# A change to a kernel

A Trainium2 kernel in Tile for eight cores. Each change is traced through the code before it is run; then its result is given, and at the end why.

## The inputs

From the reference program:

~~~python
kernel_name = 'mk_prb_d1_jaxref_r2_f980ef'
~~~

The reference program's inputs, by name, type and shape, before any split over the cores:

~~~text
L0_attn_x: bfloat16 [4, 2048, 512]
L0_attn_W_in: bfloat16 [2048, 512]
L0_attn_conv_w: bfloat16 [1024, 1, 4]
L0_attn_conv_b: bfloat16 [1024]
L0_attn_W_B: bfloat16 [64, 1024]
L0_attn_W_C: bfloat16 [1024, 64]
L0_attn_D_param: bfloat16 [1024]
L0_attn_W_out: bfloat16 [512, 1024]
L0_attn_ln_gamma: bfloat16 [512]
L0_attn_ln_beta: bfloat16 [512]
L0_ffn_gate_w: bfloat16 [8, 512]
L0_ffn_ln_gamma: bfloat16 [512]
L0_ffn_ln_beta: bfloat16 [512]
L0_ffn_fc1s: bfloat16 [8, 2048, 512]
L0_ffn_b1s: bfloat16 [8, 2048]
L0_ffn_fc2s: bfloat16 [8, 512, 2048]
L0_ffn_b2s: bfloat16 [8, 512]
~~~

## The kernel

This version passes the check below.

~~~python
import numpy as np
import ml_dtypes
import concourse.bass as bass
import concourse.tile as tile
from concourse.libnrt import PhysicalAddress, get_dma_mask_from_physical, logical_to_physical_core_id
from concourse import mybir
F32 = mybir.dt.float32
BF16 = mybir.dt.bfloat16
I32 = mybir.dt.int32
U32 = mybir.dt.uint32
ALU = mybir.AluOpType
ACTF = mybir.ActivationFunctionType
AXES = ("core_a", "core_b", "hbm")
GROUP = [list(range(8))]
def input_shard_spec():
    return {
        "L0_ffn_fc1s": (AXES, None, None),
        "L0_ffn_b1s": (AXES, None),
        "L0_ffn_fc2s": (AXES, None, None),
        "L0_ffn_b2s": (AXES, None),
    }
def kernel(tc, ins, outs):
    nc = tc.nc
    x = ins["L0_attn_x"]
    xf = x[:, :, :].flatten_outer_dims()
    out = outs[0][:, :, :].flatten_outer_dims()
    W_in, W_out = ins["L0_attn_W_in"], ins["L0_attn_W_out"]
    W_B, W_C = ins["L0_attn_W_B"], ins["L0_attn_W_C"]
    pid = nc.partition_id()
    P = 128
    pp = np.arange(P)
    tab = {}
    cols = []
    def add(name, a):
        tab[name] = (sum(c.shape[1] for c in cols), a.shape[1])
        cols.append(a.astype(np.float32))
    add("ones", np.ones((P, P)))
    add("tri", (pp[:, None] < pp[None, :]) * 1.0)
    add("ident", np.eye(P))
    add("G", ((pp[:, None] // 8) == np.arange(16)[None, :]) * 1.0)
    NPASS = 7
    add("kstep", np.stack([(pp // 8 + 1) * 16.0 ** -(i + 1) for i in range(NPASS)], 1))
    add("p64", pp[:, None] * 64)
    add("ip1", pp[:, None] + 1 + 128 * np.arange(8)[None, :])
    add("ccol", np.tile(np.arange(64)[None, :], (P, 1)))
    add("mhalf", np.full((P, 8), -0.5))
    cst_np = np.concatenate(cols, 1)
    cst_d = nc.inline_tensor(cst_np, name="cst_tab")
    iota_d = nc.inline_tensor(np.arange(1024, dtype=np.float32)[None, :], name="iota_tab")
    idb_d = nc.inline_tensor(np.eye(P).astype(ml_dtypes.bfloat16), name="idb_tab")
    dec_d = nc.inline_tensor(
        np.tile((0.95 ** np.arange(1, 1025, dtype=np.float64))[None, :], (64, 1)).astype(np.float32), name="dec_tab")
    odd_d = nc.inline_tensor(
        np.tile((np.arange(8) % 2)[:, None], (1, P)).astype(np.float32), name="odd_tab")
    v_all = nc.dram_tensor("v_all", [8192], F32)
    h_all = nc.dram_tensor("h_all", [8, 64], F32)
    CW = (128,) * 4
    CO = (0, 128, 256, 384)
    dense = [nc.dram_tensor(f"dense{i}", [8192, w], BF16) for i, w in enumerate(CW)]
    from contextlib import ExitStack
    with ExitStack() as ctx:
        cp = ctx.enter_context(tc.sbuf_pool(name="const", bufs=1))
        wp = ctx.enter_context(tc.sbuf_pool(name="work", bufs=2))
        ps_t = ctx.enter_context(tc.psum_pool(name="ps_t", bufs=2))
        ps_m = ctx.enter_context(tc.psum_pool(name="ps_m", bufs=4))
        ps_s = ctx.enter_context(tc.psum_pool(name="ps_s", bufs=2))
        warm = cp.tile([1, 2], F32, name="warm")
        nc.vector.memset(warm[:], 0.0)
        nc.scalar.activation(out=warm[:], in_=warm[:], func=ACTF.Silu)
        xo = cp.tile([P, 8, 512], BF16, name="xo")
        xsrc = xf[bass.ds(pid * 1024, 1024), :].rearrange("(p j) d -> p j d", p=P)
        idb = cp.tile([P, P], BF16, name="idb")
        nc.sync.dma_start(out=idb[:], in_=idb_d[:, :])
        wwk = cp.tile([P, 2048], BF16, name="wwk", tag="m4")
        win = wwk[:, 0:1024].rearrange("p (t d) -> p t d", t=2)
        nc.sync.dma_start(out=win, in_=W_in[bass.ds(pid * 256, 256), :].rearrange("(t p) d -> p t d", p=P))
        gw = cp.tile([8, 512], BF16, name="gw")
        nc.sync.dma_start(out=gw[:], in_=ins["L0_ffn_gate_w"][:, :])
        for h in range(2):
            nc.sync.dma_start(out=xo[:, h * 4:h * 4 + 4, :], in_=xsrc[:, h * 4:h * 4 + 4, :])
        cst = cp.tile([P, cst_np.shape[1]], F32, name="cst")
        nc.sync.dma_start(out=cst[:], in_=cst_d[:, :])
        def C(name):
            a, n = tab[name]
            return cst[:, a:a + n]
        halo = cp.tile([3, 512], BF16, name="halo")
        nc.sync.dma_start(out=halo[:], in_=xf[bass.ds((pid // 2) * 2048 + 1021, 3), :])
        odd = cp.tile([P, 1], F32, name="odd")
        nc.sync.dma_start(out=odd[:], in_=odd_d[bass.ds(pid, 1), :].rearrange("a p -> p a"))
        wO = cp.tile([P, 4, P], BF16, name="wO")
        nc.sync.dma_start(out=wO[:], in_=W_out[:, bass.ds(pid * 128, 128)].rearrange("(t p) c -> p t c", p=P))
        prm = cp.tile([40, P], BF16, name="prm")
        nc.sync.dma_start(out=prm[0:8, :], in_=ins["L0_attn_conv_b"][:].rearrange("(a p) -> a p", p=P))
        nc.sync.dma_start(out=prm[8:16, :], in_=ins["L0_attn_D_param"][:].rearrange("(a p) -> a p", p=P))
        nc.sync.dma_start(out=prm[16:32, :], in_=ins["L0_ffn_b1s"][:, :].rearrange("o (a p) -> (o a) p", p=P))
        nc.sync.dma_start(out=prm[32:36, :], in_=ins["L0_ffn_ln_gamma"][:].rearrange("(a p) -> a p", p=P))
        nc.sync.dma_start(out=prm[36:40, :], in_=ins["L0_ffn_ln_beta"][:].rearrange("(a p) -> a p", p=P))
        cwr = cp.tile([8, P, 4], BF16, name="cwr")
        nc.sync.dma_start(out=cwr[:], in_=ins["L0_attn_conv_w"][:, :, :].rearrange("(a p) o k -> a p (o k)", p=P))
        b2r = cp.tile([P, 512], BF16, name="b2r")
        nc.gpsimd.memset(b2r[:], 0.0)
        nc.sync.dma_start(out=b2r[0:1, :], in_=ins["L0_ffn_b2s"][:, :])
        bcw = cp.tile([P, 4096], BF16, name="bcw", tag="cl3")
        wB = bcw[0:64, 0:1024]
        nc.sync.dma_start(out=wB, in_=W_B[:, :])
        wC = bcw[:, 1024:1536].rearrange("p (t s) -> p t s", s=64)
        nc.sync.dma_start(out=wC, in_=W_C[:, :].rearrange("(t p) s -> p t s", p=P))
        lgb = cp.tile([P, 2, 512], BF16, name="lgb")
        nc.sync.dma_start(out=lgb[:, 0, :], in_=ins["L0_attn_ln_gamma"][:].partition_broadcast(P))
        nc.sync.dma_start(out=lgb[:, 1, :], in_=ins["L0_attn_ln_beta"][:].partition_broadcast(P))
        zero = cp.tile([P, 512], BF16, name="zero")
        nc.gpsimd.memset(zero[:], 0.0)
        onesb = cp.tile([P, P], BF16, name="onesb")
        nc.gpsimd.memset(onesb[:], 0.0)
        nc.gpsimd.memset(onesb[0:1, :], 1.0)
        nc.gpsimd.memset(bcw[64:128, 2048:4096], 0.0)
        eps = cp.tile([P, 1], F32, name="eps")
        nc.gpsimd.memset(eps[:], 1e-5)
        c95 = cp.tile([64, 1], F32, name="c95")
        nc.gpsimd.memset(c95[:], 0.95)
        iota = cp.tile([P, 1024], F32, name="iota")
        nc.sync.dma_start(out=iota[:], in_=iota_d[0, :].partition_broadcast(P))
        winb = wwk[:, 1024:2048].rearrange("p (k e) -> p k e", k=4)
        pt = ps_t.tile([P, 4, 2, P], BF16, tag="pt", name="pt")
        for dt in range(4):
            for t in range(2):
                nc.tensor.transpose(pt[:, dt, t, :], win[:, t, dt * 128:(dt + 1) * 128], idb[:])
        nc.scalar.copy(out=winb, in_=pt[:].rearrange("p k t q -> p k (t q)"))
        wot = cp.tile([P, 512], BF16, name="wot")
        pt = ps_t.tile([P, 4, P], BF16, tag="pt", name="pt")
        for t in range(4):
            nc.tensor.transpose(pt[:, t, :], wO[:, t, :], idb[:])
        nc.scalar.copy(out=wot[:], in_=pt[:].rearrange("p t q -> p (t q)"))
        winT = cp.tile([P, 8, 4, 256], BF16, name="winT", tag="big0")
        with tc.collective(replica_groups=GROUP, shared_outs=[winT[:]], sems=1, stream="w") as cc:
            (recv,) = cc.sems
            inc = cc.remote_dma_broadcast_einops(winT[:], winb, remote_sem=recv, repeat="R p k e -> S p R k e")
            wsend = cc.last_trigger
            cc.wait_inc(recv, inc, acquire=[winT[:]])
        def rstd_of(var_ap, shape, tag):
            r = wp.tile(shape, F32, tag=tag, name=tag)
            nc.vector.tensor_scalar(out=r[:], in0=var_ap, scalar1=1e-5, scalar2=None, op0=ALU.add)
            nc.gpsimd.tensor_tensor(out=r[:], in0=r[:], in1=cst[0:shape[0], tab["mhalf"][0]:tab["mhalf"][0] + shape[1]], op=ALU.pow)
            return r
        with tc.high_priority():
            st = cp.tile([P, 8, 6], F32, name="st")
            mv = cp.tile([P, 8, 2], F32, name="mv")
            for j in range(8):
                nc.vector.bn_stats(out=st[:, j, :], in_=xo[:, j, :])
            for j in range(8):
                nc.vector.bn_aggr(out=mv[:, j, :], in_=st[:, j, :])
            with tc.issue_after(wsend.ins):
                rstd = rstd_of(mv[:, :, 1], [P, 8], "rstd")
            sth = cp.tile([3, 6], F32, name="sth")
            mvh = cp.tile([3, 2], F32, name="mvh")
            nc.vector.bn_stats(out=sth[:], in_=halo[:])
            nc.vector.bn_aggr(out=mvh[:], in_=sth[:])
            with tc.issue_after(wsend.ins):
                rh = rstd_of(mvh[:, 1:2], [3, 1], "rh")
            gT = cp.tile([P, 4, 9], BF16, name="gT")
            nc.vector.memset(gT[:, :, 8:9], 1.0)
            pt = ps_t.tile([P, 4, 8], BF16, tag="pt", name="pt")
            for dt in range(4):
                nc.tensor.transpose(pt[:, dt, :], gw[:, dt * 128:(dt + 1) * 128], idb[0:8, 0:8])
            nc.scalar.copy(out=gT[:, :, 0:8], in_=pt[:])
            gsum = cp.tile([P, 8], F32, name="gsum")
            pg = ps_s.tile([P, 8], F32, tag="ps", name="pg")
            onesbb = cp.tile([P, P], BF16, name="onesbb")
            nc.vector.memset(onesbb[:], 1.0)
            for dt in range(4):
                nc.tensor.matmul(pg[:], lhsT=onesbb[:], rhs=gT[:, dt, 0:8], start=dt == 0, stop=dt == 3)
            nc.scalar.copy(out=gsum[:], in_=pg[:])
            xT = cp.tile([P, 4, 1024], BF16, name="xT", tag="x0")
            for dt in range(4):
                pt = ps_t.tile([P, 8, P], BF16, tag="pt", name="pt")
                for j in range(8):
                    nc.tensor.transpose(pt[:, j, :], xo[:, j, dt * 128:(dt + 1) * 128], idb[:])
                eng = nc.scalar.copy
                eng(out=xT[:, dt, :], in_=pt[:].rearrange("p j q -> p (j q)"))
            psc = ps_s.tile([P, 8, 8], F32, tag="ps", name="psc")
            for j in range(8):
                for dt in range(4):
                    nc.tensor.matmul(psc[:, j, :], lhsT=xT[:, dt, j * 128:(j + 1) * 128], rhs=gT[:, dt, 0:8],
                                     start=dt == 0, stop=dt == 3)
            sc = cp.tile([P, 8, 8], F32, name="sc")
            tmp = cp.tile([P, 8, 8], F32, name="tmp")
            nc.vector.tensor_tensor(out=tmp[:], in0=mv[:, :, 0:1].to_broadcast([P, 8, 8]),
                                    in1=gsum[:].unsqueeze(1).to_broadcast([P, 8, 8]), op=ALU.mult)
            nc.vector.tensor_tensor(out=sc[:], in0=psc[:], in1=tmp[:], op=ALU.subtract)
            nc.vector.tensor_tensor(out=sc[:], in0=sc[:], in1=rstd[:].unsqueeze(2).to_broadcast([P, 8, 8]), op=ALU.mult)
            nc.scalar.activation(out=sc[:], in_=sc[:], func=ACTF.Tanh)
            nc.vector.tensor_scalar(out=sc[:], in0=sc[:], scalar1=1.0, scalar2=0.5, op0=ALU.add, op1=ALU.mult)
            vT = cp.tile([8, 1024], F32, name="vT", tag="t4a")
            for h in range(2):
                pv = ps_s.tile([8, 4, P], F32, tag="ps", name="pv")
                for j in range(4):
                    lpv = nc.tensor.transpose(pv[:, j, :], sc[:, h * 4 + j, :], C("ident"))
                nc.vector.tensor_copy(out=vT[:].rearrange("e (q j) -> e j q", j=8)[:, h * 4:(h + 1) * 4, :], in_=pv[:])
            with tc.collective(replica_groups=GROUP, shared_outs=[v_all[:]], sems=1, stream="v") as cc:
                (recv,) = cc.sems
                inc = cc.remote_dma_broadcast_einops(v_all[:], vT[:], remote_sem=recv, rearrange="R S t -> S (R t)")
                vsend = cc.last_trigger
                cc.wait_inc(recv, inc, acquire=[v_all[:]])
        T = cp.tile([P, 129], F32, name="T")
        vA = T[:, 64:128]
        vB = cp.tile([P, 1024], F32, name="vB", tag="t4b")
        with tc.high_priority():
            nc.vector.tensor_copy(out=T[:, 128:129], in_=C("p64"))
            vld = nc.sync.dma_start(out=vB[:], in_=v_all[:].rearrange("(q t) -> q t", q=8).unsqueeze(0).to_broadcast([16, 8, 1024]))
            vld = nc.sync.dma_start(out=vA, in_=v_all[:].rearrange("(p c) -> p c", p=P))
        f2 = cp.tile([P, 4, 2048], BF16, name="f2", tag="nat0")
        def clear(i):
            dmas = []
            w = CW[i]
            for q in range(4):
                dmas.append(nc.sync.dma_start(
                    out=dense[i][q * 2048:(q + 1) * 2048, :].rearrange("(p r) c -> p (r c)", p=P).rearrange("p (a b) -> p a b", b=512),
                    in_=zero[:].unsqueeze(1).to_broadcast([P, w // 32, 512])))
            return dmas
        f1 = cp.tile([P, 16, 512], BF16, name="f1", tag="nat1")
        with tc.issue_after(vld.ins):
            nc.sync.dma_start(out=f1[:], in_=ins["L0_ffn_fc1s"][0].rearrange("(t p) d -> p t d", p=P))
            nc.sync.dma_start(out=f2[:], in_=ins["L0_ffn_fc2s"][0].rearrange("(t p) f -> p t f", p=P))
            lz = (clear(0) + clear(1))[-1]
        xn = cp.tile([P, 8, 512], BF16, name="xn", tag="xn")
        base = xo
        for j in range(8):
            nc.vector.tensor_scalar(out=xn[:, j, :], in0=xo[:, j, :], scalar1=mv[:, j, 0:1], scalar2=rstd[:, j:j + 1],
                                    op0=ALU.subtract, op1=ALU.mult)
        with tc.issue_after(vsend.ins):
            for j in range(8):
                nc.gpsimd.tensor_tensor(out=base[:, j, :], in0=xn[:, j, :], in1=xo[:, j, :], op=ALU.add)
                nc.gpsimd.tensor_tensor(out=base[:, j, :], in0=base[:, j, :], in1=lgb[:, 1, :], op=ALU.add)
        nc.vector.tensor_scalar(out=rh[:], in0=rh[:], scalar1=odd[0:3, :], scalar2=None, op0=ALU.mult)
        xh = cp.tile([3, 512], BF16, name="xh")
        nc.vector.tensor_scalar(out=xh[:], in0=halo[:], scalar1=mvh[:, 0:1], scalar2=rh[:], op0=ALU.subtract, op1=ALU.mult)
        xnT = cp.tile([P, 4, 1024], BF16, name="xnT", tag="x1")
        xhT = cp.tile([P, 4, 3], BF16, name="xhT")
        with tc.issue_after(lpv.ins):
            for dt in range(4):
                pt = ps_t.tile([P, 8, P], BF16, tag="pt", name="pt")
                for j in range(8):
                    nc.tensor.transpose(pt[:, j, :], xn[:, j, dt * 128:(dt + 1) * 128], idb[:])
                (nc.vector.tensor_copy if dt % 2 else nc.scalar.copy)(out=xnT[:, dt, :].rearrange("p (q j) -> p j q", j=8), in_=pt[:])
            pt = ps_t.tile([P, 4, 4], BF16, tag="pt", name="pt")
            for dt in range(4):
                nc.tensor.transpose(pt[:, dt, 0:3], xh[:, dt * 128:(dt + 1) * 128], idb[0:3, 0:3])
            nc.scalar.copy(out=xhT[:], in_=pt[:, :, 0:3])
        pp_ = cp.tile([P, 40], F32, name="pp")
        pt = ps_t.tile([P, 40], BF16, tag="pt", name="pt")
        nc.tensor.transpose(pt[:], prm[:], idb[0:40, 0:40])
        nc.scalar.copy(out=pp_[:], in_=pt[:])
        cb, Dp, b1, ga, be = pp_[:, 0:8], pp_[:, 8:16], pp_[:, 16:32], pp_[:, 32:36], pp_[:, 36:40]
        cw = cp.tile([P, 4, 8], F32, name="cw")
        pt = ps_t.tile([P, 4, 8], BF16, tag="pt", name="pt")
        for k in range(4):
            nc.tensor.transpose(pt[:, k, :], cwr[:, :, k], idb[0:8, 0:8])
        nc.scalar.copy(out=cw[:], in_=pt[:])
        def transpose_rows(dst, src, t0, n_inner, nt, engs):
            for k in range(n_inner):
                pt = ps_t.tile([P, nt, P], BF16, tag="pt", name="pt")
                for t in range(nt):
                    nc.tensor.transpose(pt[:, t, :], src[:, t0 + t, k * 128:(k + 1) * 128], idb[:])
                eng = engs[k % len(engs)]
                eng(out=dst[:, k, t0 * 128:(t0 + nt) * 128], in_=pt[:].rearrange("p t q -> p (t q)"))
        ACP, VCP = nc.scalar.copy, nc.vector.tensor_copy
        def win_t(row, dt):
            return winT[:, row // 256, dt, row % 256:row % 256 + 128]
        sg = cp.tile([P, 8, 1024], BF16, name="sg", tag="sg")
        xi = cp.tile([P, 8, 1028], BF16, name="xi", tag="xi")
        def project(row, c):
            pm = ps_m.tile([P, 512], F32, tag="pm", name="pm")
            for dt in range(4):
                pmm[0] = nc.tensor.matmul(pm[:], lhsT=win_t(row, dt), rhs=xnT[:, dt, c * 512:(c + 1) * 512], start=dt == 0, stop=dt == 3)
            return pm
        def unit(n):
            et, c = n % 16 // 2, n % 2
            pm = project((0 if n < 16 else 1024) + et * 128, c)
            if n < 16:
                nc.scalar.copy(out=xi[:, et, 4 + c * 512:4 + (c + 1) * 512], in_=pm[:])
            else:
                nc.scalar.activation(out=sg[:, et, c * 512:(c + 1) * 512], in_=pm[:], func=ACTF.Silu)
        last = [lpv]
        todo = iter(range(32))
        def units(k):
            with tc.issue_after(last[0].ins):
                for n in [n for _, n in zip(range(k), todo)]:
                    unit(n)
            last[0] = pmm[0]
        pmm = [None]
        ph = ps_s.tile([P, 8, 4], F32, tag="ps", name="ph")
        for et in range(8):
            for dt in range(4):
                nc.tensor.matmul(ph[:, et, 0:3], lhsT=win_t(et * 128, dt), rhs=xhT[:, dt, :], start=dt == 0, stop=dt == 3)
        nc.scalar.copy(out=xi[:, :, 1:4], in_=ph[:, :, 0:3])
        units(4)
        with tc.high_priority():
            lo = cp.tile([P, 1], F32, name="lo")
            nc.vector.memset(lo[:], 0.0)
            for i in range(NPASS):
                thr = wp.tile([P, 1], F32, name="thr")
                nc.vector.tensor_tensor(out=thr[:], in0=lo[:], in1=C("kstep")[:, i:i + 1], op=ALU.add)
                junk = wp.tile([P, 1024], BF16, name="junk", tag="t2", bufs=4)
                cnt = wp.tile([P, 1], F32, name="cnt")
                nc.vector.tensor_scalar(out=junk[:], in0=vB[:], scalar1=thr[:], scalar2=None, op0=ALU.is_ge, op1=ALU.add,
                                        accum_out=cnt[:])
                gc = wp.tile([P, 16], F32, name="gc")
                nc.vector.tensor_scalar(out=gc[:], in0=C("G"), scalar1=cnt[:], scalar2=None, op0=ALU.mult)
                pc = ps_s.tile([P, 16], F32, tag="ps", name="pc")
                with tc.issue_after(last[0].ins):
                    last[0] = nc.tensor.matmul(pc[:], lhsT=C("ones"), rhs=gc[:], start=True, stop=True)
                units(2)
                jk = wp.tile([P, 16], F32, name="jk")
                jj = wp.tile([P, 1], F32, name="jj")
                nc.vector.tensor_scalar(out=jk[:], in0=pc[:], scalar1=1023.5, scalar2=None, op0=ALU.is_ge, op1=ALU.add,
                                        accum_out=jj[:])
                nc.vector.scalar_tensor_tensor(out=lo[:], in0=jj[:], scalar=float(16.0 ** -(i + 1)), in1=lo[:],
                                               op0=ALU.mult, op1=ALU.add)
            gt = cp.tile([P, 64], F32, name="gt")
            eq = cp.tile([P, 64], F32, name="eq")
            c2 = cp.tile([P, 2], F32, name="c2")
            nc.vector.tensor_scalar(out=gt[:], in0=vA, scalar1=lo[:], scalar2=None, op0=ALU.is_gt, op1=ALU.add,
                                    accum_out=c2[:, 0:1])
            nc.vector.tensor_scalar(out=eq[:], in0=vA, scalar1=lo[:], scalar2=None, op0=ALU.is_equal, op1=ALU.add,
                                    accum_out=c2[:, 1:2])
            po = ps_s.tile([P, 1], F32, tag="ps", name="po")
            with tc.issue_after(last[0].ins):
                nc.tensor.matmul(po[:], lhsT=C("ones"), rhs=c2[:, 0:1], start=True, stop=False)
                last[0] = nc.tensor.matmul(po[:], lhsT=C("tri"), rhs=c2[:, 1:2], start=False, stop=True)
            units(1)
            one64 = C("ones")[:, 0:64]
            eqs = cp.tile([P, 64], F32, name="eqs")
            nc.vector.tensor_tensor_scan(out=eqs[:], data0=one64, data1=eq[:], initial=0.0, op0=ALU.mult, op1=ALU.add)
            room = cp.tile([P, 1], F32, name="room")
            nc.vector.tensor_scalar(out=room[:], in0=po[:], scalar1=-1.0, scalar2=1024.5, op0=ALU.mult, op1=ALU.add)
            nc.vector.scalar_tensor_tensor(out=eq[:], in0=eqs[:], scalar=room[:], in1=eq[:], op0=ALU.is_le, op1=ALU.mult)
            sel = gt
            nc.vector.tensor_tensor(out=sel[:], in0=gt[:], in1=eq[:], op=ALU.add)
            rank = eqs
            nc.vector.tensor_tensor_scan(out=rank[:], data0=one64, data1=sel[:], initial=0.0, op0=ALU.mult, op1=ALU.add)
            po = ps_s.tile([P, 1], F32, tag="ps", name="po")
            with tc.issue_after(last[0].ins):
                last[0] = nc.tensor.matmul(po[:], lhsT=C("tri"), rhs=rank[:, 63:64], start=True, stop=True)
            units(2)
            off = cp.tile([P, 2], F32, name="off")
            nc.vector.tensor_copy(out=off[:, 0:1], in_=po[:])
            nc.vector.tensor_tensor(out=off[:, 1:2], in0=off[:, 0:1], in1=rank[:, 63:64], op=ALU.add)
            nc.vector.scalar_tensor_tensor(out=T[:, 0:64], in0=rank[:], scalar=off[:, 0:1], in1=sel[:], op0=ALU.add, op1=ALU.mult)
            M = cp.tile([P, 1024], F32, name="M", tag="m4")
            for h in range(2):
                s = slice(h * 512, h * 512 + 512)
                nc.vector.tensor_scalar(out=M[:, s], in0=iota[:, s], scalar1=off[:, 0:1], scalar2=None, op0=ALU.is_ge)
                nc.vector.scalar_tensor_tensor(out=M[:, s], in0=iota[:, s], scalar=off[:, 1:2], in1=M[:, s], op0=ALU.is_lt, op1=ALU.mult)
            idx = cp.tile([P, 8], I32, name="idx")
            kw = cp.tile([P, 8], F32, name="kw")
            cc_ = cp.tile([P, 8], F32, name="cc_")
            jk2 = cp.tile([P, 64], F32, name="jk2")
            xg = cp.tile([P, 8, 512], BF16, name="xg", tag="x0")
            idxu = idx[:].bitcast(U32)
            Rv = cp.tile([P, 8, 128], F32, name="Rv", tag="t4a")
            for a0 in (0, 2, 4, 6):
                pm = ps_s.tile([P, 2, 129], F32, tag="ps", name="pmx")
                with tc.issue_after(last[0].ins):
                  for a in (0, 1):
                    last[0] = nc.tensor.matmul(pm[:, a, :], lhsT=M[:, (a0 + a) * 128:(a0 + a + 1) * 128], rhs=T[:], start=True, stop=True)
                for a in (0, 1):
                    nc.vector.scalar_tensor_tensor(out=jk2[:], in0=pm[:, a, 0:64], scalar=C("ip1")[:, a0 + a:a0 + a + 1], in1=C("ccol"),
                                                   op0=ALU.is_equal, op1=ALU.mult, accum_out=cc_[:, a0 + a:a0 + a + 1])
                lidx = nc.vector.tensor_tensor(out=idx[:, a0:a0 + 2], in0=cc_[:, a0:a0 + 2], in1=pm[:, :, 128], op=ALU.add)
                for a in (a0, a0 + 1):
                    gat = nc.gpsimd.indirect_dma_start(out=xg[:, a, :], out_offset=None, in_=xf,
                                                       in_offset=bass.IndirectOffsetOnAxis(ap=idxu[:, a:a + 1], axis=0),
                                                       oob_is_err=False)
                nc.scalar.copy(out=Rv[:, a0:a0 + 2, :], in_=pm[:, :, 0:128])
        f1T = cp.tile([P, 4, 2048], BF16, name="f1T", tag="big1")
        for g in range(8):
            units(2)
            with tc.issue_after(last[0].ins):
                pt = ps_t.tile([P, 8, P], BF16, tag="pt", name="pt")
                for t in range(8):
                    last[0] = nc.tensor.transpose(pt[:, t, :], f1[:, g // 4 * 8 + t, g % 4 * 128:(g % 4 + 1) * 128], idb[:])
                nc.scalar.copy(out=f1T[:, g % 4, g // 4 * 1024:(g // 4 + 1) * 1024], in_=pt[:].rearrange("p t q -> p (t q)"))
        with tc.issue_after(lz.ins):
            for d in clear(2) + clear(3):
                tc.add_manual_dep(d.ins, gat.ins.name, mybir.DependencyInfo(mybir.DependencyClass.Sync, mybir.DependencyReason.DATA),
                                  reason="the gathers first")
        u = xi[:, :, 4:1028]
        with tc.issue_after(lidx.ins):
            for et in range(8):
                for c in (1, 0):
                    acc = wp.tile([P, 512], F32, name="acc", tag="t2", bufs=4)
                    o = 1 + c * 512
                    nc.vector.tensor_scalar(out=acc[:], in0=xi[:, et, o:o + 512], scalar1=cw[:, 0, et:et + 1], scalar2=cb[:, et:et + 1],
                                            op0=ALU.mult, op1=ALU.add)
                    for k in range(1, 4):
                        nc.vector.scalar_tensor_tensor(out=acc[:], in0=xi[:, et, o + k:o + k + 512], scalar=cw[:, k, et:et + 1],
                                                       in1=acc[:], op0=ALU.mult, op1=ALU.add)
                    th = wp.tile([P, 512], BF16, name="th")
                    nc.scalar.activation(out=th[:], in_=acc[:], func=ACTF.Tanh, scale=0.5)
                    nc.vector.tensor_scalar(out=th[:], in0=th[:], scalar1=1.0, scalar2=None, op0=ALU.add)
                    lcv = nc.gpsimd.tensor_tensor(out=u[:, et, c * 512:(c + 1) * 512], in0=th[:], in1=acc[:], op=ALU.mult)
        Dh = cp.tile([P, 8], F32, name="Dh")
        nc.vector.tensor_scalar(out=Dh[:], in0=Dp, scalar1=0.5, scalar2=None, op0=ALU.mult)
        yg = xg
        yT = cp.tile([P, 4, 1024], BF16, name="yT", tag="x1")
        sg2 = cp.tile([P, 8, 6], F32, name="sg2")
        mv2 = cp.tile([P, 8, 2], F32, name="mv2")
        r2 = cp.tile([P, 8], F32, name="r2")
        with tc.high_priority():
            for h in range(2):
                hs_ = slice(h * 4, h * 4 + 4)
                with tc.issue_after(lidx.ins):
                    for a in range(h * 4, h * 4 + 4):
                        nc.vector.bn_stats(out=sg2[:, a, :], in_=xg[:, a, :])
                        nc.vector.bn_aggr(out=mv2[:, a, :], in_=sg2[:, a, :])
                nc.vector.tensor_scalar(out=r2[:, hs_], in0=mv2[:, hs_, 1], scalar1=1.0 + 1e-5, scalar2=1e-10, op0=ALU.mult, op1=ALU.add)
                nc.gpsimd.tensor_tensor(out=r2[:, hs_], in0=r2[:, hs_], in1=C("mhalf")[:, hs_], op=ALU.pow)
                for a in range(h * 4, h * 4 + 4):
                    nc.vector.tensor_scalar(out=yg[:, a, :], in0=xg[:, a, :], scalar1=mv2[:, a, 0:1], scalar2=r2[:, a:a + 1],
                                            op0=ALU.subtract, op1=ALU.mult)
        def expert_in(h):
            with tc.high_priority(), tc.issue_after(last[0].ins):
                for dt in range(4):
                    pt = ps_t.tile([P, 4, P], BF16, tag="pt", name="pt")
                    for a in range(4):
                        nc.tensor.transpose(pt[:, a, :], yg[:, h * 4 + a, dt * 128:(dt + 1) * 128], idb[:])
                    o, i_ = yT[:, dt, h * 512:(h + 1) * 512], pt[:].rearrange("p a q -> p (a q)")
                    if dt % 2:
                        nc.vector.tensor_scalar(out=o, in0=i_, scalar1=ga[:, dt:dt + 1], scalar2=be[:, dt:dt + 1], op0=ALU.mult, op1=ALU.add)
                    else:
                        nc.scalar.activation(out=o, in_=i_, func=ACTF.Identity, scale=ga[:, dt:dt + 1], bias=be[:, dt:dt + 1])
        for a in range(8):
            nc.vector.scalar_tensor_tensor(out=jk2[:], in0=Rv[:, a, 0:64], scalar=C("ip1")[:, a:a + 1], in1=Rv[:, a, 64:128],
                                           op0=ALU.is_equal, op1=ALU.mult, accum_out=kw[:, a:a + 1])
        f2T = cp.tile([P, 16, 512], BF16, name="f2T", tag="f2T")
        hTs = [cp.tile([P, 8, 1024], BF16, name="hTa", tag="big0")]
        def expert1(ft, c):
            pm = ps_m.tile([P, 512], F32, tag="pm", name="pm")
            for dt in range(4):
                mm = nc.tensor.matmul(pm[:], lhsT=f1T[:, dt, ft * 128:(ft + 1) * 128], rhs=yT[:, dt, c * 512:(c + 1) * 512],
                                      start=dt == 0, stop=dt == 3)
            nc.scalar.activation(out=hTs[ft // 8][:, ft % 8, c * 512:(c + 1) * 512], in_=pm[:], func=ACTF.Gelu_apprx_tanh,
                                 bias=b1[:, ft:ft + 1])
            return mm
        def fc2_t(g):
            pt = ps_t.tile([P, 2, 512], BF16, tag="pt", name="pt")
            for h in range(2):
                for t in range(4):
                    ft = g * 2 + h
                    nc.tensor.transpose(pt[:, h, t * 128:(t + 1) * 128], f2[:, t, ft * 128:(ft + 1) * 128], idb[:])
            ACP(out=f2T[:, g * 2:g * 2 + 2, :], in_=pt[:])
        expert_in(0)
        for c in range(2):
            for ft in range(8):
                last[0] = expert1(ft, c)
                if ft % 2:
                    fc2_t(c * 4 + ft // 2)
                if (ft, c) == (4, 0):
                    expert_in(1)
        hTs.append(cp.tile([P, 8, 1024], BF16, name="hTb", tag="nat0"))
        for ft in range(8, 16):
            for c in range(2):
                expert1(ft, c)
        with tc.high_priority():
            wBT = bcw[:, 1536:2048].rearrange("p (t s) -> p t s", s=64)
            pt = ps_t.tile([P, 8, 64], BF16, tag="pt", name="pt")
            for t in range(8):
                nc.tensor.transpose(pt[:, t, :], wB[:, t * 128:(t + 1) * 128], idb[0:64, 0:64])
            VCP(out=wBT, in_=pt[:])
            wCT = bcw[0:64, 2048:3072]
            pt = ps_t.tile([64, 8, P], BF16, tag="pt", name="pt")
            for t in range(8):
                nc.tensor.transpose(pt[:, t, :], wC[:, t, :], idb[:])
            VCP(out=wCT, in_=pt[:].rearrange("s t q -> s (t q)"))
            bu = cp.tile([64, 1024], F32, name="bu", tag="t4a")
            for c in range(2):
                pm = ps_m.tile([64, 512], F32, tag="pm", name="pm")
                for et in range(8):
                    nc.tensor.matmul(pm[:], lhsT=wBT[:, et, :], rhs=u[:, et, c * 512:(c + 1) * 512], start=et == 0, stop=et == 7)
                nc.vector.tensor_scalar(out=bu[:, c * 512:(c + 1) * 512], in0=pm[:], scalar1=0.025, scalar2=None, op0=ALU.mult)
            hs = bu
            nc.vector.tensor_tensor_scan(out=hs[:], data0=c95[:].to_broadcast([64, 1024]), data1=bu[:], initial=0.0,
                                         op0=ALU.mult, op1=ALU.add)
            phe = ps_s.tile([1, 64], F32, tag="ps", name="phe")
            nc.tensor.matmul(phe[:], lhsT=hs[:, 1023:1024], rhs=cst[0:64, tab["ident"][0]:tab["ident"][0] + 64], start=True, stop=True)
            hrow = cp.tile([1, 64], F32, name="hrow")
            nc.vector.tensor_copy(out=hrow[:], in_=phe[:])
            with tc.collective(replica_groups=GROUP, shared_outs=[h_all[:, :]], sems=1, stream="h") as cc:
                (recv,) = cc.sems
                inc = cc.remote_dma_broadcast_einops(h_all[:, :], hrow[:], remote_sem=recv, repeat="R o s -> S (R o) s")
                hsend = cc.last_trigger
                cc.wait_inc(recv, inc, acquire=[h_all[:, :]])
            dec = cp.tile([64, 1024], F32, name="dec", tag="t4b")
            nc.sync.dma_start(out=dec[:], in_=dec_d[:, :])
            car = cp.tile([64, 1], F32, name="car")
            nc.sync.dma_start(out=car[:], in_=h_all[bass.ds((pid // 2) * 2, 1), :].rearrange("a s -> s a"))
            nc.vector.tensor_scalar(out=car[:], in0=car[:], scalar1=odd[0:64, :], scalar2=None, op0=ALU.mult)
            hsb = bcw[0:64, 3072:4096]
            nc.vector.scalar_tensor_tensor(out=hsb, in0=dec[:], scalar=car[:], in1=hs[:], op0=ALU.mult, op1=ALU.add)
        woT = cp.tile([P, 8, 512], BF16, name="woT", tag="x1")
        with tc.issue_after(hsend.ins):
            with tc.collective(replica_groups=GROUP, shared_outs=[woT[:]], sems=1, stream="wo") as cc:
                (recv,) = cc.sems
                inc = cc.remote_dma_broadcast_einops(woT[:], wot[:], remote_sem=recv, repeat="R p d -> S p R d")
                cc.wait_inc(recv, inc, acquire=[woT[:]])
        arv = {}
        ocp = []
        scat = {}
        def expert2(h, a):
            w, o = CW[h], CO[h]
            pm = ps_m.tile([P, w], F32, tag="pm", name="pm")
            for ft in range(16):
                nc.tensor.matmul(pm[:], lhsT=hTs[ft // 8][:, ft % 8, a * 128:(a + 1) * 128], rhs=f2T[:, ft, o:o + w],
                                 start=ft == 0, stop=False)
            nc.tensor.matmul(pm[:], lhsT=onesb[:], rhs=b2r[:, o:o + w], start=False, stop=True)
            oo = wp.tile([P, 128], BF16, name="oo", bufs=8)
            ocp.append(nc.scalar.activation(out=oo[:, 0:w], in_=pm[:], func=ACTF.Copy, scale=kw[:, a:a + 1]))
            sct = nc.gpsimd.indirect_dma_start(out=dense[h][:, :], out_offset=bass.IndirectOffsetOnAxis(ap=idxu[:, a:a + 1], axis=0),
                                               in_=oo[:, 0:w], in_offset=None, oob_is_err=False)
            for one in scat.setdefault(h, []):
                tc.declare_no_dep(sct.ins, one.ins, reason="a list names a token once, so its rows do not overlap")
            scat[h].append(sct)
        def exchange(h):
            w = CW[h]
            for g, tag in enumerate((("big1",), ("nat1",), ("sg",), ("big1",))[h]):
                n = 8
                t = cp.tile([P, 8, n, w], BF16, name=f"arv{h}{g}", tag=tag)
                arv[h, g] = t
                with tc.collective(replica_groups=GROUP, shared_outs=[t[:]], sems=1, stream=f"a{h}{g}") as cc:
                    (recv,) = cc.sems
                    inc = cc.remote_dma_broadcast_einops(
                        t[:], dense[h][:, :].rearrange("(s p j) c -> s p j c", p=P, j=8)[:, :, g * n:(g + 1) * n, :],
                        remote_sem=recv, rearrange="R S p j c -> S p R j c")
                    cc.wait_inc(recv, inc, acquire=[t[:]])
        yy = u
        ylast = []
        def state_out(et):
            for c in range(2):
                pm = ps_m.tile([P, 512], F32, tag="pm", name="pm")
                nc.tensor.matmul(pm[:], lhsT=bcw[:, 2048 + et * 128:2048 + (et + 1) * 128], rhs=bcw[:, 3072 + c * 512:3072 + (c + 1) * 512], start=True, stop=True)
                s = slice(c * 512, (c + 1) * 512)
                nc.vector.scalar_tensor_tensor(out=yy[:, et, s], in0=u[:, et, s], scalar=Dh[:, et:et + 1], in1=pm[:],
                                               op0=ALU.mult, op1=ALU.add)
                ylast.append(nc.vector.tensor_tensor(out=yy[:, et, s], in0=yy[:, et, s], in1=sg[:, et, s], op=ALU.mult))
        def presum(i, q):
            A = arv[i, 0][:, :, q * 4:q * 4 + 4, :].rearrange("p r j c -> p r (j c)")
            for n in (4, 2, 1):
                nc.vector.tensor_tensor(out=A[:, 0:n], in0=A[:, 0:n], in1=A[:, n:2 * n], op=ALU.add)
            part = base[:, q * 4:q * 4 + 4, i * 128:i * 128 + 128]
            nc.vector.tensor_tensor(out=part, in0=arv[i, 0][:, 0, q * 4:q * 4 + 4, :], in1=part, op=ALU.add)
        ets = iter(range(8))
        with tc.manual_schedule(engines={mybir.EngineType.PE}):
            for h in range(4):
                for a in range(8):
                    expert2(h, a)
                    if (h, a) in ((0, 6), (0, 7), (1, 1), (1, 2), (1, 4), (1, 5), (1, 7), (2, 0)):
                        state_out(next(ets))
                    if h == 3 and a in (0, 1):
                        with tc.issue_after(ylast[-1].ins):
                            presum(0, a)
                exchange(h)
        with tc.issue_after(ylast[-1].ins):
            presum(1, 0)
            presum(1, 1)
        stz = cp.tile([P, 8, 6], F32, name="stz")
        mvz = cp.tile([P, 8, 2], F32, name="mvz")
        rss = {}
        with tc.issue_after(ocp[2].ins):
            nc.scalar.activation(out=warm[:], in_=warm[:], func=ACTF.Sqrt)
        def attend(j):
            if j % 2 == 0:
                rss[j // 2] = wp.tile([P, 2, 256], BF16, name="rs", bufs=4)
            pm = ps_m.tile([P, 512], F32, tag="pm", name="pm")
            for ct in range(8):
                nc.tensor.matmul(pm[:], lhsT=yy[:, ct, :].rearrange("p (q j) -> p j q", j=8)[:, j, :], rhs=woT[:, ct, :],
                                 start=ct == 0, stop=False)
            nc.tensor.matmul(pm[:], lhsT=idb[:], rhs=xn[:, j, :], start=False, stop=True)
            nc.vector.bn_stats(out=stz[:, j, :], in_=pm[:])
            nc.vector.bn_aggr(out=mvz[:, j, :], in_=stz[:, j, :])
            sd = wp.tile([P, 1], F32, name="sd")
            nc.scalar.activation(out=sd[:], in_=mvz[:, j, 1:2], func=ACTF.Sqrt, bias=eps[:])
            rz = wp.tile([P, 1], F32, name="rz")
            nc.vector.reciprocal(out=rz[:], in_=sd[:])
            nb = wp.tile([P, 1], F32, name="nb")
            nc.vector.scalar_tensor_tensor(out=nb[:], in0=mvz[:, j, 0:1], scalar=-1.0, in1=rz[:], op0=ALU.mult, op1=ALU.mult)
            zn = wp.tile([P, 512], BF16, name="zn")
            nc.scalar.activation(out=zn[:], in_=pm[:], func=ACTF.Identity, scale=rz[:], bias=nb[:])
            nc.vector.tensor_tensor(out=zn[:], in0=zn[:], in1=lgb[:, 0, :], op=ALU.mult)
            nc.vector.tensor_tensor(out=rss[j // 2][:, j % 2, :], in0=zn[:, 0:256], in1=base[:, j, 0:256], op=ALU.add)
            nc.vector.tensor_tensor(out=base[:, j, 256:512], in0=zn[:, 256:512], in1=base[:, j, 256:512], op=ALU.add)
        big = {}
        place = {(0, 0): ("nat0", 0), (0, 1): ("nat0", 1), (0, 2): ("f2T", 0), (0, 3): ("f2T", 1),
                 (1, 0): ("big0", 0), (1, 1): ("big0", 1), (1, 2): ("nat1", 0), (1, 3): ("nat1", 1)}
        def col_of(h, k):
            tag, n = place[h, k]
            if tag not in big:
                big[tag] = cp.tile([P, 2, 8, 512], BF16, name=f"col_{tag}", tag=tag)
            return big[tag][:, n]
        def combine(h, k):
            if h == 0:
                rs = rss[k]
            else:
                rs = wp.tile([P, 2, 256], BF16, name="rt", bufs=4)
                pm = ps_m.tile([P, 2, 256], F32, tag="pm", name="pm")
                for i in (2, 3):
                    for r in range(8):
                        nc.tensor.matmul(pm[:, :, (i - 2) * 128:(i - 1) * 128], lhsT=idb[:], rhs=arv[i, 0][:, r, k * 2:k * 2 + 2, :],
                                         start=r == 0, stop=r == 7)
                nc.vector.tensor_tensor(out=rs[:], in0=pm[:], in1=base[:, k * 2:k * 2 + 2, 256:512], op=ALU.add)
            col = col_of(h, k)
            ov = out.rearrange("(r p j) c -> p r j c", p=P, j=8)[:, :, k * 2:k * 2 + 2, h * 256:(h + 1) * 256]
            with tc.collective(replica_groups=GROUP, shared_outs=[col], sems=1, stream=f"c{h}{k}") as cc:
                (recv,) = cc.sems
                for arm in tc.SwitchCoreId([mybir.EngineType.Pool, mybir.EngineType.SP]):
                    lg = arm.logical
                    rank = lg % 8
                    pas = [logical_to_physical_core_id(lg - rank + i, arm.node_id_4 & 1, trn_type="TRN2") for i in range(8)]
                    me, to = pas[rank], pas[0]
                    dst = PhysicalAddress.from_phys(to)
                    if rank:
                        cc.remote_dma(col[:, rank, :], rs[:].rearrange("p j c -> p (j c)"), remote_sem=recv, pid=dst.pnc, routing_id=arm.pa.rid,
                                      dma_engine_mask=get_dma_mask_from_physical(me, to))
                    else:
                        cc.wait_entry_barrier(synchronizes=[col])
                        n = sum(bin(get_dma_mask_from_physical(i, to)).count("1") for i in pas[1:])
                        cc.wait_inc(recv, n, acquire=[col])
                        nc.sync.dma_start(out=ov[:, 0], in_=rs[:])
                        for jj in range(2):
                            nc.sync.dma_start(out=ov[:, 1:8, jj], in_=col[:, 1:8, jj * 256:(jj + 1) * 256])
        for step in ("a0", "a1", "c00", "a2", "a3", "c01", "a4", "c10", "c11", "a5", "c02", "c12", "a6", "a7", "c03", "c13"):
            if step[0] == "a":
                attend(int(step[1]))
            else:
                combine(int(step[1]), int(step[2]))
~~~

## The check

Each version is built for the chip and then run in the instruction-level simulator with its race detector on. The run must end, and the outputs must be finite and agree with the reference within bounds. A version can fail by a data race, a semaphore race, a deadlock, NaN or inf, wrong values, a read of memory that it has not written, or a refusal by the build. The simulator fills memory that was never written with NaN and refuses most reads of bytes that still belong to an earlier tile. Tile gives a tile its slot at its first write; tiles of one tag take their slots in the order in which the code first writes them, while other ready work may be reordered; a deadlock over slots is found when the kernel is built.

## Change 1, to the kernel above

~~~diff
--- before.py
+++ after.py
@@ -287,6 +287,13 @@
                 for n in [n for _, n in zip(range(k), todo)]:
                     unit(n)
             last[0] = pmm[0]
+        f1T = cp.tile([P, 4, 2048], BF16, name="f1T", tag="big1")
+        def fc1_t(g):
+            with tc.issue_after(last[0].ins):
+                pt = ps_t.tile([P, 8, P], BF16, tag="pt", name="pt")
+                for t in range(8):
+                    last[0] = nc.tensor.transpose(pt[:, t, :], f1[:, g // 4 * 8 + t, g % 4 * 128:(g % 4 + 1) * 128], idb[:])
+                nc.scalar.copy(out=f1T[:, g % 4, g // 4 * 1024:(g // 4 + 1) * 1024], in_=pt[:].rearrange("p t q -> p (t q)"))
         pmm = [None]
         ph = ps_s.tile([P, 8, 4], F32, tag="ps", name="ph")
         for et in range(8):
@@ -310,6 +317,8 @@
                 with tc.issue_after(last[0].ins):
                     last[0] = nc.tensor.matmul(pc[:], lhsT=C("ones"), rhs=gc[:], start=True, stop=True)
                 units(2)
+                if i:
+                    fc1_t(i - 1)
                 jk = wp.tile([P, 16], F32, name="jk")
                 jj = wp.tile([P, 1], F32, name="jj")
                 nc.vector.tensor_scalar(out=jk[:], in0=pc[:], scalar1=1023.5, scalar2=None, op0=ALU.is_ge, op1=ALU.add,
@@ -372,37 +381,32 @@
                                                        in_offset=bass.IndirectOffsetOnAxis(ap=idxu[:, a:a + 1], axis=0),
                                                        oob_is_err=False)
                 nc.scalar.copy(out=Rv[:, a0:a0 + 2, :], in_=pm[:, :, 0:128])
-        f1T = cp.tile([P, 4, 2048], BF16, name="f1T", tag="big1")
-        for g in range(8):
-            units(2)
-            with tc.issue_after(last[0].ins):
-                pt = ps_t.tile([P, 8, P], BF16, tag="pt", name="pt")
-                for t in range(8):
-                    last[0] = nc.tensor.transpose(pt[:, t, :], f1[:, g // 4 * 8 + t, g % 4 * 128:(g % 4 + 1) * 128], idb[:])
-                nc.scalar.copy(out=f1T[:, g % 4, g // 4 * 1024:(g // 4 + 1) * 1024], in_=pt[:].rearrange("p t q -> p (t q)"))
+        for g in (6, 7):
+            units(3)
+            fc1_t(g)
+        units(1)
         with tc.issue_after(lz.ins):
             for d in clear(2) + clear(3):
                 tc.add_manual_dep(d.ins, gat.ins.name, mybir.DependencyInfo(mybir.DependencyClass.Sync, mybir.DependencyReason.DATA),
                                   reason="the gathers first")
         u = xi[:, :, 4:1028]
-        with tc.issue_after(lidx.ins):
-            for et in range(8):
-                for c in (1, 0):
-                    acc = wp.tile([P, 512], F32, name="acc", tag="t2", bufs=4)
-                    o = 1 + c * 512
-                    nc.vector.tensor_scalar(out=acc[:], in0=xi[:, et, o:o + 512], scalar1=cw[:, 0, et:et + 1], scalar2=cb[:, et:et + 1],
-                                            op0=ALU.mult, op1=ALU.add)
-                    for k in range(1, 4):
-                        nc.vector.scalar_tensor_tensor(out=acc[:], in0=xi[:, et, o + k:o + k + 512], scalar=cw[:, k, et:et + 1],
-                                                       in1=acc[:], op0=ALU.mult, op1=ALU.add)
-                    th = wp.tile([P, 512], BF16, name="th")
-                    nc.scalar.activation(out=th[:], in_=acc[:], func=ACTF.Tanh, scale=0.5)
-                    nc.vector.tensor_scalar(out=th[:], in0=th[:], scalar1=1.0, scalar2=None, op0=ALU.add)
-                    lcv = nc.gpsimd.tensor_tensor(out=u[:, et, c * 512:(c + 1) * 512], in0=th[:], in1=acc[:], op=ALU.mult)
+        for et in range(8):
+            for c in (1, 0):
+                acc = wp.tile([P, 512], F32, name="acc", tag="t2", bufs=4)
+                o = 1 + c * 512
+                nc.vector.tensor_scalar(out=acc[:], in0=xi[:, et, o:o + 512], scalar1=cw[:, 0, et:et + 1], scalar2=cb[:, et:et + 1],
+                                        op0=ALU.mult, op1=ALU.add)
+                for k in range(1, 4):
+                    nc.vector.scalar_tensor_tensor(out=acc[:], in0=xi[:, et, o + k:o + k + 512], scalar=cw[:, k, et:et + 1],
+                                                   in1=acc[:], op0=ALU.mult, op1=ALU.add)
+                th = wp.tile([P, 512], BF16, name="th")
+                nc.scalar.activation(out=th[:], in_=acc[:], func=ACTF.Tanh, scale=0.5)
+                nc.vector.tensor_scalar(out=th[:], in0=th[:], scalar1=1.0, scalar2=None, op0=ALU.add)
+                lcv = nc.gpsimd.tensor_tensor(out=u[:, et, c * 512:(c + 1) * 512], in0=th[:], in1=acc[:], op=ALU.mult)
         Dh = cp.tile([P, 8], F32, name="Dh")
         nc.vector.tensor_scalar(out=Dh[:], in0=Dp, scalar1=0.5, scalar2=None, op0=ALU.mult)
         yg = xg
-        yT = cp.tile([P, 4, 1024], BF16, name="yT", tag="x1")
+        yT = [cp.tile([P, 4, 512], BF16, name="yTa", tag="m4")]
         sg2 = cp.tile([P, 8, 6], F32, name="sg2")
         mv2 = cp.tile([P, 8, 2], F32, name="mv2")
         r2 = cp.tile([P, 8], F32, name="r2")
@@ -418,17 +422,16 @@
                 for a in range(h * 4, h * 4 + 4):
                     nc.vector.tensor_scalar(out=yg[:, a, :], in0=xg[:, a, :], scalar1=mv2[:, a, 0:1], scalar2=r2[:, a:a + 1],
                                             op0=ALU.subtract, op1=ALU.mult)
-        def expert_in(h):
+        def expert_in(h, dt):
             with tc.high_priority(), tc.issue_after(last[0].ins):
-                for dt in range(4):
-                    pt = ps_t.tile([P, 4, P], BF16, tag="pt", name="pt")
-                    for a in range(4):
-                        nc.tensor.transpose(pt[:, a, :], yg[:, h * 4 + a, dt * 128:(dt + 1) * 128], idb[:])
-                    o, i_ = yT[:, dt, h * 512:(h + 1) * 512], pt[:].rearrange("p a q -> p (a q)")
-                    if dt % 2:
-                        nc.vector.tensor_scalar(out=o, in0=i_, scalar1=ga[:, dt:dt + 1], scalar2=be[:, dt:dt + 1], op0=ALU.mult, op1=ALU.add)
-                    else:
-                        nc.scalar.activation(out=o, in_=i_, func=ACTF.Identity, scale=ga[:, dt:dt + 1], bias=be[:, dt:dt + 1])
+                pt = ps_t.tile([P, 4, P], BF16, tag="pt", name="pt")
+                for a in range(4):
+                    last[0] = nc.tensor.transpose(pt[:, a, :], yg[:, h * 4 + a, dt * 128:(dt + 1) * 128], idb[:])
+                o, i_ = yT[h][:, dt, :], pt[:].rearrange("p a q -> p (a q)")
+                if dt % 2:
+                    nc.vector.tensor_scalar(out=o, in0=i_, scalar1=ga[:, dt:dt + 1], scalar2=be[:, dt:dt + 1], op0=ALU.mult, op1=ALU.add)
+                else:
+                    nc.scalar.activation(out=o, in_=i_, func=ACTF.Identity, scale=ga[:, dt:dt + 1], bias=be[:, dt:dt + 1])
         for a in range(8):
             nc.vector.scalar_tensor_tensor(out=jk2[:], in0=Rv[:, a, 0:64], scalar=C("ip1")[:, a:a + 1], in1=Rv[:, a, 64:128],
                                            op0=ALU.is_equal, op1=ALU.mult, accum_out=kw[:, a:a + 1])
@@ -437,7 +440,7 @@
         def expert1(ft, c):
             pm = ps_m.tile([P, 512], F32, tag="pm", name="pm")
             for dt in range(4):
-                mm = nc.tensor.matmul(pm[:], lhsT=f1T[:, dt, ft * 128:(ft + 1) * 128], rhs=yT[:, dt, c * 512:(c + 1) * 512],
+                mm = nc.tensor.matmul(pm[:], lhsT=f1T[:, dt, ft * 128:(ft + 1) * 128], rhs=yT[c][:, dt, :],
                                       start=dt == 0, stop=dt == 3)
             nc.scalar.activation(out=hTs[ft // 8][:, ft % 8, c * 512:(c + 1) * 512], in_=pm[:], func=ACTF.Gelu_apprx_tanh,
                                  bias=b1[:, ft:ft + 1])
@@ -449,14 +452,18 @@
                     ft = g * 2 + h
                     nc.tensor.transpose(pt[:, h, t * 128:(t + 1) * 128], f2[:, t, ft * 128:(ft + 1) * 128], idb[:])
             ACP(out=f2T[:, g * 2:g * 2 + 2, :], in_=pt[:])
-        expert_in(0)
+        for dt in range(4):
+            expert_in(0, dt)
+            units(1)
+        yT.append(cp.tile([P, 4, 512], BF16, name="yTb", tag="x1"))
         for c in range(2):
             for ft in range(8):
-                last[0] = expert1(ft, c)
+                with tc.issue_after(last[0].ins):
+                    last[0] = expert1(ft, c)
                 if ft % 2:
                     fc2_t(c * 4 + ft // 2)
-                if (ft, c) == (4, 0):
-                    expert_in(1)
+                if c == 0 and ft >= 4:
+                    expert_in(1, ft - 4)
         hTs.append(cp.tile([P, 8, 1024], BF16, name="hTb", tag="nat0"))
         for ft in range(8, 16):
             for c in range(2):
~~~

### Trace

1. The diff in order.
 - Hunk 1: `f1T` (tag `big1`) and a helper `fc1_t(g)` are defined before the selection loop; it uses `pt` in `ps_t`, reads `f1`, and updates `last[0]`.
 - Hunk 2: `if i: fc1_t(i - 1)` inside the pass loop.
 - Hunk 3: the eight-trip loop becomes `units(3); fc1_t(g)` for g = 6, 7, then `units(1)`; the convolution loses `issue_after(lidx.ins)`; `yT` becomes a list whose first half `yTa` takes tag `m4`.
 - Hunk 4: `expert_in(h, dt)` does one `dt` and updates `last[0]`.
 - Hunk 5: `expert1` reads `yT[c][:, dt, :]`.
 - Hunk 6: `expert_in(0, dt)` alternates with `units(1)`; `yTb` takes `x1`; `expert1` is chained; `expert_in(1, ft - 4)` follows ft = 4..7.

2. Are all 32 projections still made? `todo = iter(range(32))`. `units(4)` makes 0..3; seven passes of `units(2)` make 4..17; `units(1)` makes 18; `units(2)` makes 19 and 20. Then 3 + 3 + 1 make 21..27, and four `units(1)` make 28..31, exactly 32. In `zip(range(k), todo)` the range is exhausted first, so no item is dropped. Units 0..15 write all of `xi` before the convolution is traced; 28..31 write `sg` (et 6 and 7), traced before `state_out` reads it. Every column has its writer.

3. Is `f1T` completely written? Passes i = 1..6 call g = 0..5, and the late loop calls 6 and 7. g = 0 reads `f1[:, 0..7, 0:128]` and writes `f1T[:, 0, 0:1024]`; g = 5 reads t 8..15, columns 128:256, and writes `f1T[:, 1, 1024:2048]`; g = 7 writes `f1T[:, 3, 1024:2048]`. All eight blocks exist before `expert1`. `f1T` is the first tile of `big1`, so nothing older holds that slot. The helper is defined above `pmm = [None]` but called only after it.

4. Can the earlier transposes lock up? `fc1_t(0)` needs the `f1` DMA, queued after `vld`, which needs the `v` collective. `vB` in the same loop needs that collective already. The chain at pass i is `pc` matmul, two units, eight transposes, next `pc` matmul. `f1` depends on nothing in the selection, so no edge goes back. The `pt` tile is 8·128·2 = 2048 bytes, one bank, and ScalarE empties it. The earlier `pt` tiles (`xnT`, `xhT`, `prm`, `cwr`) wait on nothing from the passes. `issue_after` binds the traced PE instructions; the ScalarE copy gets its order from the data. No cycle.

5. What did the removed `issue_after(lidx.ins)` protect? `acc` shares tag `t2` (4 slots) with `junk`: 512·4 and 1024·2 are both 2048 bytes. The seven `junk` tiles are first written before any `acc`, so `acc` follows the last `junk`, and no `junk` ever needs a slot held by `acc`. The removal therefore makes no slot cycle. `acc` 0 takes the next rotating slot once its `junk` is read.

6. Does the convolution in place then race with units? For one `et`, c = 1 reads columns 513..1027 of `xi` and writes 516..1027; c = 0 reads 1..515 and writes 4..515. The code order (1, 0) keeps columns 513..515 unmodified for c = 1. The writers of `xi` (units 0..15 and the halo copy to 1:4) are traced earlier, so the reads wait on them. The GpSimd multiply reads `th` and `acc` and writes `u`, all in SBUF, which is legal for that engine; Tile's dependency on those accesses supplies the waits. The lost edge was ordering for speed only.

7. Does `yTa` fit `m4` without hitting `M`? `wwk` is 2048·2, `M` 1024·4, `yTa` 4·512·2: each 4096 bytes. The last readers of `M` are the matmuls for a0 = 6, traced before `expert_in`; further, `yg` for h = 0 depends on gathers whose indices come from those products. `yTa`'s first write waits for the release of `M`. The order in the tag is `wwk`, `M`, `yTa`; closed.

8. Does `yTb` overwrite `xnT` while units 28..31 still read it? They run between the four `expert_in(0, dt)`, and `yTb` is first written by `expert_in(1, 0)` after `expert1(4, 0)`. Those reads are therefore traced, and on the PE chain, before that write. `woT` follows `yTb` in `x1` and waits for the c = 1 reads up to ft = 15. Slot size stays 8192 bytes because of `xnT` and `woT`.

9. The subtler point is `big0`: `hTs = [cp.tile(... tag="big0")]` is called before units 28..31, which still read `winT` in that slot. Does the tile() call take the slot away? A slot passes at the first write, and `hTa` is first written by the Gelu of `expert1(0, 0)`, after `units(1)` has made unit 31. `winT`'s release depends on all its accessors, these matmuls included. The matmuls of unit 31 need only `xnT`, `winT` and a free `pm`, none of which waits on `hTa`. The read is valid.

10. Does every `yT` read have a writer? `expert_in(0, 0..3)` fills `yTa[:, dt, :]` before c = 0. At c = 0, ft = 4, 5, 6, 7 call `expert_in(1, 0..3)`; c = 1 starts afterwards, and the append precedes both. `expert1(8..15, c)` reads both halves. Shapes agree: output [128, 512], `pt` [128, 4·128], in PSUM of 1 KiB, read by VectorE or ScalarE, which the Trainium skill's PSUM page allows for any dtype.

11. Can the new PE chain deadlock over `pt` or `pm`? At ft = 5 the order is `expert1(5, 0)`, `fc2_t(2)`, `expert_in(1, 1)`. `fc2_t` needs only `f2` and a `pt` slot; its copy needs `f2T`. `expert_in(1, ·)` waits for `yg` of the second half, which comes from gathers and DVE, independent of the experts. `fc2_t` still takes g = 0..7, so `hTb` in `nat0` gets its slot after all of `f2` is read. `pm` slots are drained by Gelu or Silu, which need nothing later. The chain always advances.

12. The accumulation flags are unchanged: `start` at dt = 0 and `stop` at dt = 3 in each `pm`, and units never share a bank with an open expert group, since each has its own `pm`. Space does not grow: no tag is new, and none gets a larger largest tile or more `bufs`.

13. No step found an unwritten read, an unordered pair or a cycle. The riskiest new access is the read of `winT` by units 28..31 after the call that makes `hTa` in the same tag; it is closed by `hTa`'s first write being the Gelu in `expert1(0, 0)`, traced after those units. The forecast is that the version passes.

Verdict before the run: it passes the check (chance of passing: 85 in 100).

### Result

The version passed the check.

## Why change 1 passed

A near version deadlocked:

~~~text
concourse.bass_interp.DeadlockException: Deadlock detected!
Tile arv00_1704 (needed by I-1706, InstRemoteDMABroadcastHostgenTriggerAnt from kernel.py::535) is waiting for a slot of tag 'big1' of pool 'const' (bufs=1); all of that tag's slots are held by f1T_438.
Tile arv20_2132 (needed by I-2134, InstRemoteDMABroadcastHostgenTriggerAnt from kernel.py::535) is waiting for a slot of tag 'sg' of pool 'const' (bufs=1); all of that tag's slots are held by sg_436.
Tile yT_1052 (needed by I-1099, InstActivation from kernel.py::434) is waiting for a slot of tag 'x1' of pool 'const' (bufs=1); all of that tag's slots are held by xnT_377.
[cut]
~~~

From that version to this one:

~~~diff
--- before.py
+++ after.py
@@ -407,5 +407,5 @@
         nc.vector.tensor_scalar(out=Dh[:], in0=Dp, scalar1=0.5, scalar2=None, op0=ALU.mult)
         yg = xg
-        yT = cp.tile([P, 4, 1024], BF16, name="yT", tag="x1")
+        yT = [cp.tile([P, 4, 512], BF16, name="yTa", tag="m4")]
         sg2 = cp.tile([P, 8, 6], F32, name="sg2")
         mv2 = cp.tile([P, 8, 2], F32, name="mv2")
@@ -428,5 +428,5 @@
                 for a in range(4):
                     last[0] = nc.tensor.transpose(pt[:, a, :], yg[:, h * 4 + a, dt * 128:(dt + 1) * 128], idb[:])
-                o, i_ = yT[:, dt, h * 512:(h + 1) * 512], pt[:].rearrange("p a q -> p (a q)")
+                o, i_ = yT[h][:, dt, :], pt[:].rearrange("p a q -> p (a q)")
                 if dt % 2:
                     nc.vector.tensor_scalar(out=o, in0=i_, scalar1=ga[:, dt:dt + 1], scalar2=be[:, dt:dt + 1], op0=ALU.mult, op1=ALU.add)
@@ -441,5 +441,5 @@
             pm = ps_m.tile([P, 512], F32, tag="pm", name="pm")
             for dt in range(4):
-                mm = nc.tensor.matmul(pm[:], lhsT=f1T[:, dt, ft * 128:(ft + 1) * 128], rhs=yT[:, dt, c * 512:(c + 1) * 512],
+                mm = nc.tensor.matmul(pm[:], lhsT=f1T[:, dt, ft * 128:(ft + 1) * 128], rhs=yT[c][:, dt, :],
                                       start=dt == 0, stop=dt == 3)
             nc.scalar.activation(out=hTs[ft // 8][:, ft % 8, c * 512:(c + 1) * 512], in_=pm[:], func=ACTF.Gelu_apprx_tanh,
@@ -456,4 +456,5 @@
             expert_in(0, dt)
             units(1)
+        yT.append(cp.tile([P, 4, 512], BF16, name="yTb", tag="x1"))
         for c in range(2):
             for ft in range(8):
~~~

The place that could most easily break is the first write of the expert input while projections are still to come. `units(1)` now runs between the calls `expert_in(0, dt)`, and each of units 28..31 reads `xnT`, which holds the only slot of tag `x1`.

In the near version `yT` was one tile of tag `x1`. Its first write, the activation of `expert_in(0, 0)`, needed that slot, while `xnT` could be released only after unit 31, which the code places later. Tiles wait for a slot at their first write. Until `yT` is written, the `pt` tiles of `expert_in(0, 0)` and `expert_in(0, 1)` cannot be emptied and hold both slots of `ps_t`; the transposes of `expert_in(0, 2)` need a third, and `last[0]` chains units 30 and 31 behind those transposes. The message names the slot at the head of this cycle: `yT_1052` waits for tag `x1`, held by `xnT_377`. The waits of `arv00` on `f1T` and `arv20` on `sg` are likely consequences, as both holders have later users.

Here the line `yT = [cp.tile([P, 4, 512], BF16, name="yTa", tag="m4")]` puts the first half in the slot of `M`, whose last readers are the matmuls for `a0 = 6`, already traced. `yTb` keeps `x1` but is first written by `expert_in(1, 0)` after `expert1(4, 0)`, when all 32 units have read `xnT`. The same reasoning covers `hTa` and `winT` in `big0`. The rule, slot at first write, comes from the stated check and the message.

On a chip. No chip run of this version is shown, and a pass in the simulator leaves that open.

The trace in hindsight. The forecast was right. Steps 7 and 8 decided it: `yTa` follows `M` in `m4`, and `yTb` is first written after unit 31 has read `xnT`. Step 9 applied the same test to `hTa` and `winT`.

Four steps are false in a detail, without effect on the verdict. Step 2 says that units 0..15 write all of `xi`: they write columns 4..1027, the halo copy writes 1..3, and column 0 has no writer and no reader. Step 5 speaks of `junk` being read; nothing reads it, so its slot is free once its write is done. Step 7 takes the indices behind `yg` for h = 0 from the `a0 = 6` products; rows a = 0..3 come from a0 = 0 and 2, and it is `issue_after(lidx.ins)` that puts their `bn_stats` after the last index. Step 9 says that unit 31 needs only `xnT`, `winT` and a free `pm`; it is also chained behind the transposes of `expert_in(0, 3)`, which need a `pt` slot, and a chain of that kind closed the cycle in the near version.

Step 13 ranks `winT` as riskiest; the near run shows `xnT` in `x1` was the sharper place, and step 8 had closed it. The pass settles the doubts over slots.

To carry over. When reads of an old tile are moved later than the code that fills a new tile, compare the new tile's first write with the old tile's last read for every tag with one buffer, and expect a build-time deadlock where the write comes first and the remaining reads are chained behind work that waits on it.
